# A change to a kernel

A Trainium2 kernel in raw Bass. Each change is traced through the code before it is run; then its result is given, and at the end why.

## The inputs

From the reference program:

~~~python
kernel_name = 'mk_seq_preln_d1_jaxref_r4_a006e2'
~~~

The reference program's inputs, by name, type and shape:

~~~text
L0_attn_x: float32 [2, 2048, 256]
L0_attn_wq: float32 [256, 256]
L0_attn_bq: float32 [256]
L0_attn_wk: float32 [256, 256]
L0_attn_bk: float32 [256]
L0_attn_wv: float32 [256, 256]
L0_attn_bv: float32 [256]
L0_attn_wo: float32 [256, 256]
L0_attn_bo: float32 [256]
L0_attn_w3d: float32 [3, 256]
L0_attn_b3d: float32 [3]
L0_ffn_gate_w: float32 [8, 256]
L0_ffn_gate_bias: float32 [8]
L0_ffn_w1: float32 [8, 256, 256]
L0_ffn_w3: float32 [8, 256, 256]
L0_ffn_w2: float32 [8, 256, 256]
L0_ffn_sw1: float32 [512, 256]
L0_ffn_sw3: float32 [512, 256]
L0_ffn_sw2: float32 [256, 512]
~~~

## The kernel

This version passes the check below. Parts that the changes do not touch are left out, as marked.

~~~python
import concourse.bass as bass
from concourse import mybir
from contextlib import ExitStack
P = 128
NB, S, D = 2, 2048, 256
NT = NB * S // P
TB = S // P
GT = 4
GB = TB // GT
KC = D // P
NX, TOPK = 8, 2
XW = D + NX
PW = 4 + NX
MW = XW + PW
VW = 2 * XW + 2
TRI = sum(S - P * k for k in range(TB))
KR = 32
NR = P
# ... lines 19 to 24 left out
NE = 8
NG = NT // GT
NS = 512
MC = NS // P
NSLOT = NT * TOPK + NX - 1
N_CHOSEN = 19
RW = D + 6
MEAN, RSTD, FIRST, HOME, W1, DW = range(D, RW)
NYS = 4
# ... lines 34 to 44 left out
def wide_tile(T, i):
    return flat(T[:, bass.ds(i, 1), 0:XW])
def flat(ap):
    return ap.rearrange("p a n -> p (a n)")
def tile_of(T, i):
    return flat(T[:, bass.ds(i, 1), 0:D])
def attention_and_experts(nc, x, wv, bv, woT, bo, w3dT, b3d, gateT, gate_bias, wT, sw13T, sw2T, out):
# ... lines 52 to 57 left out
    outer = ExitStack()
    X = outer.enter_context(nc.sbuf_tensor("X", [P, NT, XW], f32))
    st1 = outer.enter_context(nc.sbuf_tensor("st1", [P, NT, 6], f32))
# ... lines 61 to 72 stand in the diff
        wmv = sb("wmv", [P, KC, 2])
        M_hi = sb("M_hi", [P, KC, MW], f32r)
# ... lines 75 to 78 left out
        shift = sb("shift", [P, XW])
# ... lines 80 to 87 left out
        mv = sb("mv", [P, TB, 2])
        std = sb("std", [P, TB])
        rstd = sb("rstd", [P, TB])
        VO = sb("VO", [P, TB, VW], f32r)
# ... lines 92 to 97 left out
        terms = sb("terms", [P, TB, 9])
        t3 = sb("t3", [P, TB, 3])
# ... lines 100 to 112 stand in the diff
                return first.enter_context(nc.sbuf_tensor(name, shape, f32))
            wv_raw = early("wv_raw", [P, KC, D])
            woT_raw = early("woT_raw", [P, KC, D])
# ... lines 116 to 122 left out
        bank = [ctx.enter_context(nc.psum_tensor(f"a_bank{i}", [P, 512], f32)) for i in range(8)]
# ... lines 124 to 126 left out
        w3_ps, reach_ps = bank[3][:, 0:PW], bank[3][:, PW:PW + 3]
        wo_ps, wog_ps = bank[6], bank[7][:, 0:KC * NX]
        P_ps = bank[4][:, 0:GT * PW].rearrange("p (t c) -> p t c", t=GT)
# ... lines 130 to 135 stand in the diff
        s_wo = sem("s_wo")
        s_w3 = sem("s_w3")
# ... lines 138 to 143 left out
        s_wor = sem("s_wor")
        s_wog = sem("s_wog")
# ... lines 146 to 151 stand in the diff
        s_Mps = sem("s_Mps")
        s_const = sem("s_const")
# ... lines 154 to 161 left out
        s_std = sem("s_std")
        s_rstd = sem("s_rstd")
        s_T = sem("s_T")
        s_xth = sem("s_xth")
        s_xtl = sem("s_xtl")
        s_vps = [sem(f"s_vps{i}") for i in range(2)]
        s_pps = sem("s_pps")
        s_voh = sem("s_voh")
# ... lines 170 to 183 left out
        s_q = sem("s_q")
# ... lines 185 to 191 left out
        s_eb = sem("s_eb")
        s_acc = sem("s_acc")
        s_rd = sem("s_rd")
        s_x1 = sem("s_x1")
# ... lines 196 to 203 left out
        blocks = [(Q, kt) for Q in range(GB) for kt in range(GT * Q + GT)]
        NBLK = len(blocks)
# ... lines 206 to 225 left out
        def _(sp):
# ... lines 227 to 233 left out
            for i in range(0, NSLOT, 9):
                w = min(9, NSLOT - i)
                sp.dma_start(xs_p[:, i:i + w, :], blank[:, :].unsqueeze(1).to_broadcast([P, w, RW]))\
                  .then_inc(s_zero, 16)
            sp.wait_ge(s_zero, 128)
# ... lines 239 to 244 stand in the diff
            pool.memset(part[:, :], 0.0).then_inc(s_const, 1)
            pool.memset(eps_col[:, :], EPS).then_inc(s_const, 1)
            pool.memset(mean_of[:, :], 1.0 / D).then_inc(s_const, 1)
            pool.memset(w3_raw[:, :, 3:4], 0.0).then_inc(s_const, 1)
            pool.memset(one_zero[:, :, 0], 1.0).then_inc(s_const, 1)
            pool.memset(one_zero[:, :, 1], 0.0).then_inc(s_const, 1)
            pool.memset(blank[:, :], 0.0).then_inc(s_const, 1)
            pool.iota(no_row[:, :], pattern=[[P, NSLOT]], base=TOPK * NT * P, channel_multiplier=1,
                      allow_small_or_imprecise_dtypes=True).then_inc(s_const, 1)
            pool.wait_ge(s_const, 9)
            pool.memset(blank[:, FIRST:FIRST + 1], -1.0).then_inc(s_const, 1)
            pool.affine_select(out=ident[:, :], in_=ident[:, :], compare_op=ALU.not_equal, fill=1.0, base=0,
                               pattern=[[-1, P]], channel_multiplier=1).then_inc(s_const, 1)
            for b in range(NB):
# ... lines 259 to 264 left out
                if b == 0:
# ... lines 266 to 270 left out
                    for k in range(2):
                        pool.tensor_copy(bv_all[:, k, :, :], bv_col[:, k, :].unsqueeze(2).to_broadcast([P, KC, P]))\
# ... lines 273 to 279 stand in the diff
                    pool.wait_ge(s_e2, b * NBLK + sq_blocks.index((kt // GT, kt)) + 1 + NQ)
                    pool.affine_select(out=blk, in_=blk, compare_op=ALU.is_ge, fill=1.0e30, base=0,
                                       pattern=[[1, P]], channel_multiplier=-1).then_inc(s_diag, 1)
                    pool.wait_ge(s_diag, 2 * (b * TB + kt) + 1)
                    pool.affine_select(out=blk, in_=blk, compare_op=ALU.not_equal, fill=0.0, base=0,
                                       pattern=[[1, P]], channel_multiplier=-1).then_inc(s_diag, 1)
# ... lines 286 to 291 left out
                if b == 0:
                    pool.wait_ge(s_c, 1)
                    pool.wait_ge(s_bo, 16)
                    pool.tensor_tensor(shift[:, 0:D], shift[:, 0:D], bo_all[:, :], ALU.add).then_inc(s_shift, 1)
                    pool.wait_ge(s_shift, 1)
# ... lines 297 to 306 stand in the diff
                if b == 0:
                    pool.wait_ge(s_f, N_POS)
                group_shift(2)
                if b > 0:
                    group_shift(3)
                for kt in range(half):
# ... lines 313 to 324 stand in the diff
            act.dma_start(woT_raw[:, :, :], woT.rearrange("(c p) n -> p c n", c=KC)).then_inc(s_wo, 16)
            act.dma_start(w3_raw[:, :, 0:3], w3dT.rearrange("(c p) n -> p c n", c=KC)).then_inc(s_w3, 16)
# ... lines 327 to 333 left out
            for b in range(NB):
# ... lines 335 to 338 left out
                def group_hi(g):
                    for c in range(KC):
                        act.wait_ge(s_T, KC * (b * GB + g) + c + 1)
                        act.activation(XT_hi[:, g % 2, c, :], T_ps[g % 2][c][:, :], ACT.Copy).then_inc(s_xth, 1)
# ... lines 343 to 409 left out
                for half in halves:
# ... lines 411 to 419 left out
                    for Q in half:
                        for kt in range(GT * Q + GT):
                            blk = block_of(Q, kt)[0]
                            act.activation(blk, blk, ACT.Exp, scale=-SCALE).then_inc(s_exp, 1)
                            if n - AHEAD >= N_HI_POOL:
                                high_part(n - AHEAD)
# ... lines 426 to 432 stand in the diff
            dve.sem_inc(s_vol, GT)
            dve.sem_inc(s_e2, NQ)
            dve.sem_inc(s_x1, 2 * GT)
# ... lines 436 to 443 left out
            def first_statistics(g):
# ... lines 445 to 448 left out
                for t in range(g * GT, g * GT + GT):
                    dve.wait_ge(s_st, t + 1)
                    dve.bn_aggr(mv[:, t, :], st[:, t, :]).then_inc(s_mv, 1)
            def over_std(b, g0, n):
                tiles = slice(g0 * GT, (g0 + n) * GT)
                dve.wait_ge(s_std, b * GB + g0 + n)
# ... lines 455 to 461 stand in the diff
                    dve.tensor_tensor(XT_lo[:, g % 2, c, :], T_ps[g % 2][c][:, :],
                                      XT_hi[:, g % 2, c, :].bitcast(f32), ALU.subtract).then_inc(s_xtl, 1)
            dve.wait_ge(s_const, 11)
            dve.tensor_copy(VO[:, :, XW:XW + 2], one_zero[:, :, :]).then_inc(s_M, 1)
# ... lines 466 to 510 left out
            for b in range(NB):
# ... lines 512 to 608 left out
                def finish(Q, j):
# ... lines 610 to 619 left out
                    dve.wait_ge(s_xc, t + 1)
                    dve.scalar_tensor_tensor(out=wide_tile(X, t), in0=O_ps[Q % 2][j][:, 0:XW], scalar=rden[:, j:j + 1],
# ... lines 622 to 627 stand in the diff
                    if b + 1 < NB and 0 <= n - N_STAT <= TB:
                        statistics(b + 1, n - N_STAT)
                    if Q > 0 and kt < GT - 1:
# ... lines 631 to 640 stand in the diff
        @block.tensor
        def _(pe):
            pe.sem_inc(s_eb, NE)
            pe.wait_ge(s_const, 11)
            def group_transpose(b, g):
                G = b * GB + g
                pe.wait_ge(s_x[g], 16 * b + 16)
                for c in range(KC):
                    pe.wait_ge(s_xtl, KC * G + c + 1)
                    for j in range(GT):
                        mm = pe.transpose(T_ps[g % 2][c][:, j * P:(j + 1) * P],
                                          X[:, G * GT + j, c * P:(c + 1) * P], ident[:, :])
                    mm.then_inc(s_T, 1)
            def positions(b):
                g = GB - 1
                G = b * GB + g
# ... lines 657 to 665 left out
            def values(b, g, tiles):
                G = b * GB + g
# ... lines 668 to 722 left out
            for b in range(NB):
# ... lines 724 to 763 left out
                first = len(halves[0])
                need = {(0, 0): 2, (1, 0): 3, (1, GT): 4, (2, 0): 6, (2, 2 * GT): 7, (3, 3 * GT): 8}
                for n, (Q, kt) in enumerate(sq_blocks):
# ... lines 767 to 774 left out
                    pe.matmul(Q_ps[n % NQ][:, 0:w], KTl[0:NR, key], QT[0:NR, q0:q0 + w], start=False, stop=True)\
                      .then_inc(s_q, 1)
                    if Q == first - 1 and N_FIRST + kt < len(TURNS):
                        turn(N_FIRST + kt)
                for n, (Q, kt) in enumerate(blocks):
# ... lines 780 to 785 stand in the diff
                    q0 = max(kt, GT * Q)
                    for qt in range(q0, GT * Q + GT):
                        j = qt - GT * Q
                        if kt == 0:
                            pe.wait_ge(s_x1, b * TB + GT * Q + j + 1)
# ... lines 791 to 795 left out
                        mm = pe.matmul(O_ps[Q % 2][j][:, 0:XW + 2], E_lo[:, n % NE, cols], VO[:, kt, 0:XW + 2],
                                       start=False, stop=(kt == qt))
                        if kt == qt and j < GT - 1:
                            mm.then_inc(s_acc, 1)
                    mm.then_inc(s_eb, 1)
    with ExitStack() as ctx:
        def sb(name, shape, dt=f32):
# ... lines 803 to 811 stand in the diff
        pick = [sb(f"pick{k}", [P, NT, NX]) for k in range(TOPK)]
        tmp = sb("tmp", [P, NT, NX])
        chosen = sb("chosen", [P, NT, NX], bf16)
        red = sb("red", [P, NT])
        red2 = sb("red2", [P, NT])
        biased = sb("biased", [P, NT, NX])
# ... lines 818 to 824 stand in the diff
        home = sb("home", [P, NSLOT])
# ... lines 826 to 851 stand in the diff
            with nc.sbuf_tensor("W_lo", [P, KC, NX, 3 * D], f32r) as W_lo:
# ... lines 853 to 889 stand in the diff
        s_T = sem("f_T")
        s_xth = sem("f_xth")
        s_xtl = sem("f_xtl")
        s_g = sem("f_g")
        s_u = sem("f_u")
        s_sg = sem("f_sg")
        s_hf = sem("f_hf")
        s_hh = sem("f_hh")
        s_hl = sem("f_hl")
        s_hu = sem("f_hu")
        s_z = sem("f_z")
        s_zf = sem("f_zf")
        s_r = sem("f_r")
        s_ex = sem("f_ex")
        s_cnt = sem("f_cnt")
        s_slot = sem("f_slot")
# ... lines 906 to 909 left out
        s_wr = sem("f_wr")
        s_wrh = sem("f_wrh")
# ... lines 912 to 924 left out
        s_yst = [sem(f"f_yst{i}") for i in range(NYS)]
        s_yg = [sem(f"f_yg{g}") for g in range(NG)]
        s_meta = sem("f_meta")
        s_mt = sem("f_mt")
        s_y = sem("f_y")
# ... lines 930 to 935 stand in the diff
        def group_to_add(n):
            return {2: [0], 3: [1], 4: [2], 5: [3, 4], 6: [5], 7: [6]}.get(n - MC * HALF, [])
        def pairs_to_add(n):
            return {1: [0], 2: [1], 3: [2], 4: [3, 4], 5: [5], 6: [6], 7: [7]}.get(n - MC * HALF, [])
        def rows_back(v):
            return 16 * len(range(v, NSLOT, NYS))
        block = ctx.enter_context(nc.Block())
        @block.sync
# ... lines 944 to 951 stand in the diff
            sp.wait_ge(s_T, KC * HALF)
            for g in range(NG):
                sp.wait_ge(s_sc[g], 16 * TOPK * GT)
            for k in range(4):
                sp.dma_start(XS[:, k, :], xs_p[:, k, :]).then_inc(s_xs[k], 16)
# ... lines 957 to 962 left out
            for g in range(NG):
                for k in range(TOPK):
                    sp.dma_start(YG[:, g * GT:(g + 1) * GT, k, :],
                                 ys_p[:, k * NT + g * GT:k * NT + (g + 1) * GT, :]).then_inc(s_yg[g], 16)
            for g in range(NG):
                for t in range(g * GT, g * GT + GT):
                    sp.wait_ge(s_y, t + 1)
                    sp.dma_start(out_v[:, t, :], X[:, t, 0:D]).then_inc(s_out, 16)
# ... lines 971 to 1000 stand in the diff
                                        in_=X[:, t, 0:RW], in_offset=None).then_inc(s_sc[t // GT], 16)
            pool.wait_ge(s_home, 1)
            pool.wait_ge(s_slot, 1)
# ... lines 1004 to 1027 left out
            for i in range(NSLOT):
# ... lines 1029 to 1032 left out
                pool.indirect_dma_start(out=ys, out_offset=bass.IndirectOffsetOnAxis(ap=to_row[:, i:i + 1], axis=0),
                                        in_=YS[:, i % NYS, :], in_offset=None).then_inc(s_yst[i % NYS], 16)
# ... lines 1035 to 1041 stand in the diff
                    act.wait_ge(s_T, KC * G + c + 1)
                    act.activation(XT_hi[:, place(G), c, :], T_ps[c][:, :], ACT.Copy).then_inc(s_xth, 1)
# ... lines 1044 to 1048 left out
            def chunk_hi(n):
                act.wait_ge(s_hf, n + 1)
                if n >= 2:
                    act.wait_ge(s_hu, n - 1)
                act.activation(h_hi[:, n % 2, :], hf[:, n % 2, :], ACT.Copy).then_inc(s_hh, 1)
            def shared(groups):
                for G in groups:
# ... lines 1056 to 1075 stand in the diff
                act.activation(hT_hi[:, v, :, :], HT_ps[v][:, 0:D].rearrange("p (c n) -> p c n", c=KC), ACT.Copy)\
                   .then_inc(s_hTh, 1)
            def silu(i, v):
                act.wait_ge(s_s1, i + 1)
                act.activation(sr[:, v, :], S_ps[v][:, 0:D], ACT.Silu).then_inc(s_sr, 1)
# ... lines 1081 to 1100 left out
            group_hi(HALF)
            for v in range(NYS):
                act.wait_ge(s_yst[v], rows_back(v))
# ... lines 1104 to 1110 stand in the diff
            def normalised(out, t):
                return dve.tensor_scalar(out, tile_of(X, t), flat(mv[:, bass.ds(t, 1), 0:1]), rstd[:, bass.ds(t, 1)],
                                         ALU.subtract, ALU.mult)
            def group_xn(G):
                for j in range(GT):
                    normalised(XN[:, place(G), j, :], G * GT + j).then_inc(s_xn, 1)
            def group_lo(G):
                for c in range(KC):
# ... lines 1119 to 1124 stand in the diff
                ins.then_inc(s_r, 1)
                dve.wait_ge(s_r, step[0])
            def over_e(ap):
                return ap[:, :].unsqueeze(2).to_broadcast([P, NT, NX])
# ... lines 1129 to 1170 stand in the diff
            done(dve.tensor_scalar(n_i[:, :], upto[:, :, NT - 1], float(P - 1), None, ALU.add))
            done(dve.tensor_scalar(n_j[:, :], n_i[:, :], P.bit_length() - 1, None, ALU.logical_shift_right))
# ... lines 1173 to 1175 left out
            done(dve.tensor_tensor(base[:, :], ends[:, :], n_f[:, :], ALU.subtract))
            done(dve.tensor_scalar(base[:, :], base[:, :], float(P), None, ALU.mult))
# ... lines 1178 to 1184 stand in the diff
                done(dve.tensor_reduce(red[:, :], tmp[:, :, :], AX.X, ALU.add))
                dve.tensor_copy(slot[k][:, :], red[:, :]).then_inc(s_slot, 1)
# ... lines 1187 to 1205 left out
            def add_shared(G, z):
                if z == 0:
                    dve.wait_ge(s_z, G + 1)
                else:
                    dve.wait_ge(s_hu, MC * G + MC)
                dve.wait_ge(s_sc[G], 16 * TOPK * GT)
                xz = X[:, G * GT + 2 * z:G * GT + 2 * z + 2, 0:D]
                dve.tensor_tensor(xz, xz, Z_ps[z][:, :].rearrange("p (t n) -> p t n", t=2), ALU.add).then_inc(s_zf, 1)
# ... lines 1214 to 1225 stand in the diff
                            for g in group_to_add(n):
# ... lines 1227 to 1246 stand in the diff
            shared(range(HALF))
            def hidden_lo(i, v):
# ... lines 1249 to 1288 left out
        def _(pe):
# ... lines 1290 to 1293 left out
            def group_transpose(G):
                pe.wait_ge(s_xn, GT * G + GT)
                for c in range(KC):
                    pe.wait_ge(s_xtl, N_XTL + KC * (G - 1) + c + 1)
                    for j in range(GT):
                        mm = pe.transpose(T_ps[c][:, j * P:(j + 1) * P], XN[:, place(G), j, c * P:(c + 1) * P],
                                          ident[:, :])
                    mm.then_inc(s_T, 1)
# ... lines 1302 to 1312 left out
            def outputs(n):
                G, m = n // MC, n % MC
                pe.wait_ge(s_hl, n + 1)
                for j in range(GT):
# ... lines 1317 to 1319 left out
                    mm = three(Z_ps[j // 2][:, (j % 2) * D:(j % 2 + 1) * D], h_hi[:, n % 2, tok],
# ... lines 1321 to 1325 left out
            def shared(groups, ahead):
                for G in groups:
                    for n in range(MC * G, MC * G + MC):
                        if n not in ahead:
# ... lines 1330 to 1348 stand in the diff
            pe.wait_ge(s_zf, 2 * HALF)
            expert_reg = [pe.alloc_register(f"expert{q}") for q in range(4)]
# ... lines 1351 to 1355 left out
            def transpose_tokens(i, v, slot4, k4):
                pe.wait_ge(s_sn, i + 1)
                pe.wait_ge(s_xsl, i + 1)
                for c in range(KC):
                    mm = pe.transpose(XT_ps[v][:, c * P:(c + 1) * P], XSN[:, i % 2, c * P:(c + 1) * P], ident[:, :])
# ... lines 1361 to 1421 left out
~~~

## The check

Each version is built for the chip and then run in the instruction-level simulator with its race detector on. The run must end, and the outputs must be finite and agree with the reference within bounds. A version can fail by a data race, a semaphore race, a deadlock, NaN or inf, wrong values, a read of memory that it has not written, or a refusal by the build. The simulator fills memory that was never written with NaN and refuses most reads of bytes that still belong to an earlier tile. The race detector takes semaphore waits and drains, with what follows from them, as order. Queue order serves between TensorE's matmuls and transposes, except in the row-tile case below; on another engine it does not order a compute instruction's write after an earlier compute instruction's read, whatever the distance. It also counts as data races, when nothing orders them, two engines on one PSUM bank and 32-partition quadrant, reads included; two matmuls from different row tiles of one tiling mode into one bank and quadrant; and two Pool instructions in which different Q7 cores both read or both write the same 16 partitions, the cores being counted from each operand's start partition. A wait on an engine's compute instruction covers its earlier compute instructions. Most reads of SBUF or PSUM bytes last written under another tensor's name are refused, padding included.

## Change 1, to the kernel above

~~~diff
--- before.py
+++ after.py
@@ -61,12 +61,40 @@
     mv1 = outer.enter_context(nc.sbuf_tensor("mv1", [P, NT, 2], f32))
     ident = outer.enter_context(nc.sbuf_tensor("ident", [P, P], f32))
     eps_col = outer.enter_context(nc.sbuf_tensor("eps_col", [P, 1], f32))
+    std1 = outer.enter_context(nc.sbuf_tensor("std1", [P, NT], f32))
+    rstd1 = outer.enter_context(nc.sbuf_tensor("rstd1", [P, NT], f32))
     table = outer.enter_context(nc.sbuf_tensor("table", [P, 1], f32))
+    before = outer.enter_context(nc.sbuf_tensor("before", [P, P], bf16))
+    ones_b = outer.enter_context(nc.sbuf_tensor("ones_b", [P, P], bf16))
+    one8 = outer.enter_context(nc.sbuf_tensor("one8", [P, NX], f32))
+    keep = outer.enter_context(nc.sbuf_tensor("keep", [P, NX, NT], f32))
+    rank = outer.enter_context(nc.sbuf_tensor("rank", [P, NX], f32))
+    tile_id = outer.enter_context(nc.sbuf_tensor("tile_id", [P, NSLOT], f32))
+    with ExitStack() as first:
+        XT_hi = first.enter_context(nc.sbuf_tensor("XT_hi", [P, 2, KC, GT * P], f32r))
+        XT_lo = first.enter_context(nc.sbuf_tensor("XT_lo", [P, 2, KC, GT * P], f32r))
+    with ExitStack() as first:
+        QT = first.enter_context(nc.sbuf_tensor("QT", [P, S], f32r))
+        KTh = first.enter_context(nc.sbuf_tensor("KTh", [P, S], f32r))
+        KTl = first.enter_context(nc.sbuf_tensor("KTl", [P, S], f32r))
+    def whole_and_low(name, shape):
+        with nc.sbuf_tensor(name + "_raw", shape, f32) as raw:
+            pass
+        return raw, outer.enter_context(nc.sbuf_tensor(name + "_lo", shape, f32r))
+    sw13_hi = outer.enter_context(nc.sbuf_tensor("sw13_hi", [P, KC, 2 * NS], f32r))
+    sw13_raw, sw13_lo = whole_and_low("sw13", [P, KC, 2 * NS])
+    sw2_hi = outer.enter_context(nc.sbuf_tensor("sw2_hi", [P, MC, D], f32r))
+    sw2_raw, sw2_lo = whole_and_low("sw2", [P, MC, D])
+    with ExitStack() as first:
+        XN = first.enter_context(nc.sbuf_tensor("XN2", [P, 2, GT, D], f32))
+        XT2_hi = first.enter_context(nc.sbuf_tensor("XT2_hi", [P, 2, KC, GT * P], f32r))
+        XT2_lo = first.enter_context(nc.sbuf_tensor("XT2_lo", [P, 2, KC, GT * P], f32r))
     with ExitStack() as ctx:
         def sb(name, shape, dt=f32):
             return ctx.enter_context(nc.sbuf_tensor(name, shape, dt))
         def sem(name):
             return ctx.enter_context(nc.semaphore(name))
+        E = sb("E", [P, TRI])
         w3_raw = sb("w3_raw", [P, KC, PW])
         mean_of = sb("mean_of", [P, P])
         wst = sb("wst", [P, KC, 6])
@@ -100,13 +128,6 @@
         t3b = sb("t3b", [P, TB, 3])
         nrm = sb("nrm", [P, TB, 2])
         nrm2 = sb("nrm2", [P, TB, 2, 2])
-        with ExitStack() as first:
-            XT_hi = first.enter_context(nc.sbuf_tensor("XT_hi", [P, 2, KC, GT * P], f32r))
-            XT_lo = first.enter_context(nc.sbuf_tensor("XT_lo", [P, 2, KC, GT * P], f32r))
-        QT = sb("QT", [P, S], f32r)
-        KTh = sb("KTh", [P, S], f32r)
-        KTl = sb("KTl", [P, S], f32r)
-        E = sb("E", [P, TRI])
         rden = sb("rden", [P, GT])
         with ExitStack() as first:
             def early(name, shape):
@@ -130,6 +151,7 @@
         F_ps = bank[4:8]
         O_ps = (bank[4:8], bank[0:4])
         Q_ps = bank[0:4]
+        N_ps = bank[4:6]
         s_x = [sem(f"s_x_group{g}") for g in range(GB)]
         s_zero = sem("s_zero")
         s_wv = sem("s_wv")
@@ -146,6 +168,16 @@
         s_wogr = sem("s_wogr")
         s_xg = sem("s_xg")
         s_st1 = sem("s_st1")
+        s_mv1 = sem("s_mv1")
+        s_std1 = sem("s_std1")
+        s_rstd1 = sem("s_rstd1")
+        s_xn0 = sem("s_xn0")
+        s_t0 = sem("s_t0")
+        s_h0 = sem("s_h0")
+        s_lgc = sem("s_lgc")
+        s_w = [sem(f"s_w{k}") for k in range(2)]
+        s_shi = sem("s_shi")
+        s_const2 = sem("s_const2")
         s_wc = sem("s_wc")
         s_w3m = sem("s_w3m")
         s_w3c = sem("s_w3c")
@@ -239,6 +271,9 @@
             sp.dma_start(xs_p[:, :, HOME:HOME + 1], no_row[:, :].unsqueeze(2), allow_slow_non_contiguous=True)\
               .then_inc(s_zero, 16)
             sp.wait_ge(s_zero, 144)
+            sp.wait_ge(s_q, NB * NBLK)
+            sp.dma_start(sw13_raw[:, :, :], sw13T.rearrange("(c p) n -> p c n", p=P)).then_inc(s_w[0], 16)
+            sp.dma_start(sw2_raw[:, :, :], sw2T.rearrange("(c p) n -> p c n", p=P)).then_inc(s_w[1], 16)
         @block.gpsimd
         def _(pool):
             pool.memset(ident[:, :], 0.0).then_inc(s_const, 1)
@@ -273,7 +308,7 @@
                             .then_inc(s_bv, 1)
                 def add_shift(tiles):
                     for t in tiles:
-                        pool.tensor_tensor(wide_tile(X, b * TB + t), wide_tile(X, b * TB + t), shift[:, :], ALU.add)\
+                        pool.tensor_tensor(tile_of(X, b * TB + t), tile_of(X, b * TB + t), shift[:, 0:D], ALU.add)\
                             .then_inc(s_xc, 1)
                 def diagonal(kt):
                     blk = E[:, off(kt):off(kt) + P]
@@ -297,10 +332,6 @@
                 pool.wait_ge(s_st, TB * (b + 1))
                 def group_shift(g):
                     pool.wait_ge(s_T, KC * ((b * GB + g) + 1))
-                    if g < GB - 1:
-                        pool.wait_ge(s_voh, b * TB + g * GT + GT)
-                    else:
-                        pool.wait_ge(s_xg, b + 1)
                     add_shift(range(g * GT, g * GT + GT))
                 group_shift(0)
                 group_shift(1)
@@ -313,12 +344,36 @@
                     diagonal(kt)
                 if b == 0:
                     group_shift(3)
+                pool.wait_ge(s_voh, b * TB + TB - GT)
+                pool.wait_ge(s_xg, b + 1)
+                logits = X[:, b * TB:(b + 1) * TB, D:XW]
+                pool.tensor_tensor(logits, logits, shift[:, D:XW].unsqueeze(1).to_broadcast([P, TB, NX]), ALU.add)\
+                    .then_inc(s_lgc, 1)
                 for n in range(NE):
                     high_part(n)
                 for kt in range(half, TB):
                     diagonal(kt)
                 for n in range(NE, N_HI_POOL):
                     high_part(n)
+                if b == 0:
+                    pool.memset(before[:, :], 1.0).then_inc(s_const2, 1)
+                    pool.memset(ones_b[:, :], 1.0)
+                    pool.memset(one8[:, :], 1.0)
+                    pool.memset(keep[:, :, 1:NT], 1.0)
+                    pool.memset(keep[:, :, 0:1], 0.0)
+                    pool.iota(rank[:, :], pattern=[[-1, NX]], base=NX, channel_multiplier=0,
+                              allow_small_or_imprecise_dtypes=True)
+                    pool.iota(tile_id[:, :], pattern=[[1, NSLOT]], base=0, channel_multiplier=0,
+                              allow_small_or_imprecise_dtypes=True)
+                    pool.wait_ge(s_const2, 1)
+                    pool.affine_select(out=before[:, :], in_=before[:, :], compare_op=ALU.is_gt, fill=0.0, base=0,
+                                       pattern=[[1, P]], channel_multiplier=-1)
+            pool.wait_ge(s_eb, (NB - 1) * NBLK + NE + blocks.index((GB - 1, GT)))
+            for w, (raw, hi, lo) in enumerate(((sw13_raw, sw13_hi, sw13_lo), (sw2_raw, sw2_hi, sw2_lo))):
+                pool.wait_ge(s_w[w], 16)
+                pool.tensor_copy(hi[:, :, :], raw[:, :, :]).then_inc(s_shi, 1)
+                pool.wait_ge(s_shi, w + 1)
+                pool.tensor_tensor(lo[:, :, :], raw[:, :, :], hi[:, :, :].bitcast(f32), ALU.subtract)
         @block.scalar
         def _(act):
             act.dma_start(wv_raw[:, :, :], wv.rearrange("(c p) n -> p c n", c=KC)).then_inc(s_wv, 16)
@@ -426,7 +481,11 @@
                             n += 1
                 for n in range(NBLK - AHEAD, NBLK):
                     high_part(n)
-            act.activation(table[:, :], eps_col[:, :], ACT.Sqrt)
+            act.wait_ge(s_mv1, TB)
+            act.activation(std1[:, 0:TB], mv1[:, 0:TB, 1], ACT.Sqrt, bias=eps_col[:, 0:1]).then_inc(s_std1, 1)
+            for c in range(KC):
+                act.wait_ge(s_t0, c + 1)
+                act.activation(XT2_hi[:, 0, c, :], N_ps[c][:, :], ACT.Copy).then_inc(s_h0, 1)
         @block.vector
         def _(dve):
             dve.sem_inc(s_xtl, 2 * KC)
@@ -455,7 +514,7 @@
                 dve.reciprocal(rstd[:, tiles], std[:, tiles]).then_inc(s_rstd, n)
             def aggregate(t):
                 dve.wait_ge(s_st1, t + 1)
-                dve.bn_aggr(mv1[:, t, :], st1[:, t, :])
+                dve.bn_aggr(mv1[:, t, :], st1[:, t, :]).then_inc(s_mv1, 1)
             def group_lo(b, g):
                 for c in range(KC):
                     dve.wait_ge(s_xth, KC * (b * GB + g) + c + 1)
@@ -622,6 +681,7 @@
                                              in1=wide_tile(X, t), op0=ALU.mult, op1=ALU.add).then_inc(s_x1, 1)
                     dve.wait_ge(s_x1, t + 1 + 2 * GT)
                     dve.bn_stats(st1[:, t, :], tile_of(X, t)).then_inc(s_st1, 1)
+                dve.wait_ge(s_lgc, b + 1)
                 for n, (Q, kt) in enumerate(blocks):
                     if n >= N_LO:
                         split_lo(n)
@@ -631,10 +691,23 @@
                         finish(Q - 1, kt)
                         if kt == GT - 2:
                             finish(Q - 1, kt + 1)
+                if b + 1 == NB:
+                    dve.wait_ge(s_std1, 1)
+                    dve.reciprocal(rstd1[:, 0:TB], std1[:, 0:TB]).then_inc(s_rstd1, 1)
+                    dve.wait_ge(s_rstd1, 1)
+                    dve.wait_ge(s_mv1, TB)
+                    for j in range(GT):
+                        dve.tensor_scalar(XN[:, 0, j, :], tile_of(X, j), mv1[:, j, 0:1], rstd1[:, j:j + 1],
+                                          ALU.subtract, ALU.mult).then_inc(s_xn0, 1)
                 for j in range(GT):
                     finish(GB - 1, j)
                     if b + 1 < NB and j == 1:
                         group_lo(b + 1, 0)
+                    if b + 1 == NB and j == 1:
+                        for c in range(KC):
+                            dve.wait_ge(s_h0, c + 1)
+                            dve.tensor_tensor(XT2_lo[:, 0, c, :], N_ps[c][:, :], XT2_hi[:, 0, c, :].bitcast(f32),
+                                              ALU.subtract)
                 if b + 1 < NB:
                     over_std(b + 1, 0, GB)
             aggregate(NT - 1)
@@ -780,6 +853,14 @@
                     if b + 1 < NB and n == NBLK - 1:
                         pe.wait_ge(s_x1, b * TB + 2 * GT + GT * (GB - 1))
                         group_transpose(b + 1, 0)
+                    if b + 1 == NB and n == NBLK - 3:
+                        pe.wait_ge(s_x1, b * TB + 2 * GT + GT * (GB - 1))
+                        pe.wait_ge(s_xn0, GT)
+                        for c in range(KC):
+                            for j in range(GT):
+                                mm = pe.transpose(N_ps[c][:, j * P:(j + 1) * P], XN[:, 0, j, c * P:(c + 1) * P],
+                                                  ident[:, :])
+                            mm.then_inc(s_t0, 1)
                     pe.wait_ge(s_el, b * NBLK + n + 1)
                     if (Q, kt) == (1, 0):
                         pe.wait_ge(s_e2, (b + 1) * NBLK + NQ)
@@ -803,9 +884,26 @@
             return ctx.enter_context(nc.sbuf_tensor(name, shape, dt))
         def sem(name):
             return ctx.enter_context(nc.semaphore(name))
-        mv = mv1
-        std = sb("std2", [P, NT])
-        rstd = sb("rstd2", [P, NT])
+        mv, std, rstd = mv1, std1, rstd1
+        XT_hi, XT_lo = XT2_hi, XT2_lo
+        with ExitStack() as first:
+            first.enter_context(nc.sbuf_tensor("rows_turned", [P, 3, 2 * KC * GT * P], f32))
+            sg = first.enter_context(nc.sbuf_tensor("sg", [P, 2, GT * P], f32))
+            h_hi = first.enter_context(nc.sbuf_tensor("h_hi", [P, 2, GT * P], f32r))
+            with nc.sbuf_tensor("hf", [P, 2, GT * P], f32) as hf:
+                pass
+            h_lo = first.enter_context(nc.sbuf_tensor("h_lo", [P, 2, GT * P], f32r))
+        XS = sb("XS", [P, 4, RW])
+        XSN = sb("XSN", [P, 2, D])
+        sr = sb("sr", [P, 2, D])
+        hr = sb("hr", [P, 2, D])
+        hT_hi = sb("hT_hi", [P, 2, KC, P], f32r)
+        hT_lo = sb("hT_lo", [P, 2, KC, P], f32r)
+        XST_hi = sb("XST_hi", [P, 2, KC, P], f32r)
+        XST_lo = sb("XST_lo", [P, 2, KC, P], f32r)
+        sb("rest", [P, 3 * 512 - 4 * 6])
+        YS = sb("YS", [P, NYS, D])
+        sb("rest2", [P, 4 * 512])
         gbias = sb("gbias", [P, NX])
         logit = sb("logit", [P, NT, NX])
         score = sb("score", [P, NT, NX])
@@ -818,7 +916,6 @@
         slot_e = sb("slot_e", [P, NT, NX])
         total = sb("total", [P, NX, NT])
         upto = sb("upto", [P, NX, NT])
-        keep = sb("keep", [P, NX, NT])
         passed = sb("passed", [P, NSLOT, NX])
         is_first = sb("is_first", [P, NSLOT])
         back = sb("back", [P, NSLOT])
@@ -826,26 +923,13 @@
         to_row = sb("to_row", [P, NSLOT], u32)
         by_weight = sb("by_weight", [P, NSLOT])
         slot = [sb(f"slot{k}", [P, NT], u32) for k in range(TOPK)]
-        rank = sb("rank", [P, NX])
-        before = sb("before", [P, P], bf16)
-        ones_b = sb("ones_b", [P, P], bf16)
-        one8 = sb("one8", [P, NX])
         n_i = sb("n_i", [P, NX], i32)
         n_j = sb("n_j", [P, NX], i32)
         n_f = sb("n_f", [P, NX])
         ends = sb("ends", [P, NX])
         base = sb("base", [P, NX])
-        tile_id = sb("tile_id", [P, NSLOT])
         which = sb("which", [P, NSLOT])
         expert = sb("expert", [P, NSLOT], i32)
-        def whole_and_low(name, shape):
-            with nc.sbuf_tensor(name + "_raw", shape, f32) as raw:
-                pass
-            return raw, sb(name + "_lo", shape, f32r)
-        sw13_hi = sb("sw13_hi", [P, KC, 2 * NS], f32r)
-        sw13_raw, sw13_lo = whole_and_low("sw13", [P, KC, 2 * NS])
-        sw2_hi = sb("sw2_hi", [P, MC, D], f32r)
-        sw2_raw, sw2_lo = whole_and_low("sw2", [P, MC, D])
         with nc.sbuf_tensor("W_hi", [P, KC, NX, 3 * D], f32r) as W_hi:
             with nc.sbuf_tensor("W_raw", [P, KC, NX, 3 * D], f32) as W_raw:
                 pass
@@ -853,37 +937,12 @@
                 pass
         YG = sb("YG", [P, NT, TOPK, D])
         sb("W_rest", [P, 2 * KC * NX * 3 * D - NT * TOPK * D])
-        with ExitStack() as first:
-            def early(name, shape, dt=f32):
-                return first.enter_context(nc.sbuf_tensor(name, shape, dt))
-            XN = early("XN2", [P, 2, GT, D])
-            sg = early("sg", [P, 2, GT * P])
-            h_hi = early("h_hi", [P, 2, GT * P], f32r)
-            with nc.sbuf_tensor("hf", [P, 2, GT * P], f32) as hf:
-                pass
-            h_lo = early("h_lo", [P, 2, GT * P], f32r)
-            XT_hi = early("XT2_hi", [P, 2, KC, GT * P], f32r)
-            XT_lo = early("XT2_lo", [P, 2, KC, GT * P], f32r)
-        XS = sb("XS", [P, 4, RW])
-        XSN = sb("XSN", [P, 2, D])
-        YS = sb("YS", [P, NYS, D])
-        sr = sb("sr", [P, 2, D])
-        hr = sb("hr", [P, 2, D])
-        hT_hi = sb("hT_hi", [P, 2, KC, P], f32r)
-        hT_lo = sb("hT_lo", [P, 2, KC, P], f32r)
-        XST_hi = sb("XST_hi", [P, 2, KC, P], f32r)
-        XST_lo = sb("XST_lo", [P, 2, KC, P], f32r)
-        sb("rest", [P, 7 * 512 - 4 * 6 - 2 * NSLOT])
         bank = [ctx.enter_context(nc.psum_tensor(f"bank{i}", [P, 512], f32)) for i in range(8)]
-        C_ps = bank[6:8]
+        C_ps = (bank[1][:, 0:NT * NX], bank[1][:, NT * NX:2 * NT * NX])
         T_ps, G_ps, U_ps, Z_ps = bank[0:2], bank[2:4], bank[4:6], bank[6:8]
         XT_ps, S_ps, HT_ps, Y_ps = bank[0:2], bank[2:4], bank[4:6], bank[6:8]
-        s_const = sem("f_const")
         s_gate = sem("f_gate")
-        s_w = [sem(f"f_w{k}") for k in range(2)]
         s_home = sem("f_home")
-        s_shi = sem("f_shi")
-        s_slo = sem("f_slo")
         s_std = sem("f_std")
         s_rstd = sem("f_rstd")
         s_xn = sem("f_xn")
@@ -930,6 +989,7 @@
         s_yy = sem("f_yy")
         s_out = sem("f_out")
         N_XTL = KC
+        N_EARLY = 3
         HALF = 6
         def place(G):
             return G % 2 if G < HALF else (G - HALF) % 2
@@ -944,8 +1004,6 @@
         def _(sp):
             sp.dma_start(gbias[:, :], gate_bias.rearrange("(a n) -> a n", a=1).to_broadcast([P, NX]))\
               .then_inc(s_gate, 16)
-            sp.dma_start(sw13_raw[:, :, :], sw13T.rearrange("(c p) n -> p c n", p=P)).then_inc(s_w[0], 16)
-            sp.dma_start(sw2_raw[:, :, :], sw2T.rearrange("(c p) n -> p c n", p=P)).then_inc(s_w[1], 16)
             for e in range(NX):
                 sp.dma_start(W_raw[:, :, e, :], wT[e, :, :].rearrange("(c p) n -> p c n", p=P))\
                   .then_inc(s_wr, 16)
@@ -971,30 +1029,9 @@
             sp.wait_ge(s_out, 16 * NT)
         @block.gpsimd
         def _(pool):
-            def const(ins):
-                ins.then_inc(s_const, 1)
-            const(pool.memset(before[:, :], 1.0))
-            const(pool.memset(ones_b[:, :], 1.0))
-            const(pool.memset(one8[:, :], 1.0))
-            const(pool.memset(keep[:, :, 1:NT], 1.0))
-            const(pool.memset(keep[:, :, 0:1], 0.0))
-            const(pool.iota(rank[:, :], pattern=[[-1, NX]], base=NX, channel_multiplier=0,
-                            allow_small_or_imprecise_dtypes=True))
-            const(pool.iota(tile_id[:, :], pattern=[[1, NSLOT]], base=0, channel_multiplier=0,
-                            allow_small_or_imprecise_dtypes=True))
-            pool.wait_ge(s_const, 7)
-            const(pool.affine_select(out=before[:, :], in_=before[:, :], compare_op=ALU.is_gt, fill=0.0, base=0,
-                                     pattern=[[1, P]], channel_multiplier=-1))
             pool.wait_ge(s_r, 1)
             pool.iota(X[:, :, HOME], pattern=[[P, NT]], base=P * NT, channel_multiplier=1,
                       allow_small_or_imprecise_dtypes=True).then_inc(s_home, 1)
-            for c in range(KC):
-                pool.wait_ge(s_shi, c + 1)
-                pool.tensor_tensor(sw13_lo[:, c, :], sw13_raw[:, c, :], sw13_hi[:, c, :].bitcast(f32), ALU.subtract)\
-                    .then_inc(s_slo, 1)
-            pool.wait_ge(s_shi, KC + 1)
-            pool.tensor_tensor(sw2_lo[:, :, :], sw2_raw[:, :, :], sw2_hi[:, :, :].bitcast(f32), ALU.subtract)\
-                .then_inc(s_slo, 1)
             def scatter(t, k):
                 pool.indirect_dma_start(out=xs,
                                         out_offset=bass.IndirectOffsetOnAxis(ap=slot[k][:, t:t + 1], axis=0),
@@ -1035,7 +1072,8 @@
         @block.scalar
         def _(act):
             act.sem_inc(s_ys, 2)
-            act.activation(std[:, :], mv[:, :, 1], ACT.Sqrt, bias=eps_col[:, 0:1]).then_inc(s_std, 1)
+            act.sem_inc(s_xth, KC)
+            act.activation(std[:, TB:NT], mv[:, TB:NT, 1], ACT.Sqrt, bias=eps_col[:, 0:1]).then_inc(s_std, 1)
             act.activation(table[:, :], eps_col[:, :], ACT.Exp)
             def group_hi(G):
                 for c in range(KC):
@@ -1056,20 +1094,16 @@
                     for n in range(MC * G, MC * G + MC):
                         gate_silu(n)
                         chunk_hi(n)
-                        if n % MC == 2 and G + 1 in groups:
+                        if n % MC == (3 if G == 0 else 2) and G + 1 in groups:
                             group_hi(G + 1)
-                        if n < KC * NX:
-                            act.activation(W_hi[:, n % KC, n // KC, :], W_raw[:, n % KC, n // KC, :],
+                        w = n - MC
+                        if w == 0:
+                            act.wait_ge(s_wr, 16 * NX)
+                        if 0 <= w < KC * NX:
+                            act.activation(W_hi[:, w % KC, w // KC, :], W_raw[:, w % KC, w // KC, :],
                                            ACT.Copy).then_inc(s_wrh, 1)
             act.wait_ge(s_r, 3)
             act.activation(tmp[:, :, :], logit[:, :, :], ACT.Exp).then_inc(s_ex, 1)
-            group_hi(0)
-            act.wait_ge(s_w[0], 16)
-            for c in range(KC):
-                act.activation(sw13_hi[:, c, :], sw13_raw[:, c, :], ACT.Copy).then_inc(s_shi, 1)
-            act.wait_ge(s_w[1], 16)
-            act.activation(flat(sw2_hi), flat(sw2_raw), ACT.Copy).then_inc(s_shi, 1)
-            act.wait_ge(s_wr, 16 * NX)
             shared(range(HALF))
             def hidden_hi(i, v):
                 act.wait_ge(s_hT, i + 1)
@@ -1104,7 +1138,8 @@
             shared(range(HALF, NG))
         @block.vector
         def _(dve):
-            dve.sem_inc(s_xtl, KC)
+            dve.sem_inc(s_xtl, 2 * KC)
+            dve.sem_inc(s_xn, GT)
             dve.sem_inc(s_xsl, 2)
             dve.sem_inc(s_hTl, 2)
             dve.sem_inc(s_hr, 2)
@@ -1119,6 +1154,16 @@
                     dve.wait_ge(s_xth, KC * G + c + 1)
                     dve.tensor_tensor(XT_lo[:, place(G), c, :], T_ps[c][:, :], XT_hi[:, place(G), c, :].bitcast(f32),
                                       ALU.subtract).then_inc(s_xtl, 1)
+            def hidden_whole(n):
+                dve.wait_ge(s_sg, n + 1)
+                dve.wait_ge(s_u, n + 1)
+                if n >= 2:
+                    dve.wait_ge(s_hu, n - 1)
+                dve.tensor_tensor(hf[:, n % 2, :], U_ps[n % 2][:, :], sg[:, n % 2, :], ALU.mult).then_inc(s_hf, 1)
+            def hidden_low(n):
+                dve.wait_ge(s_hh, n + 1)
+                dve.tensor_tensor(h_lo[:, n % 2, :], hf[:, n % 2, :], h_hi[:, n % 2, :].bitcast(f32),
+                                  ALU.subtract).then_inc(s_hl, 1)
             step = [0]
             def done(ins):
                 step[0] += 1
@@ -1129,42 +1174,47 @@
             def over_t(ap):
                 return ap[:, :].unsqueeze(1).to_broadcast([P, NT, NX])
             dve.wait_ge(s_std, 1)
-            dve.reciprocal(rstd[:, :], std[:, :]).then_inc(s_rstd, 1)
+            dve.reciprocal(rstd[:, TB:NT], std[:, TB:NT]).then_inc(s_rstd, 1)
             dve.wait_ge(s_rstd, 1)
             done(dve.tensor_tensor(logit[:, :, :], X[:, :, D:XW], over_e(rstd), ALU.mult))
             done(dve.tensor_reduce(red[:, :], logit[:, :, :], AX.X, ALU.max))
             done(dve.tensor_tensor(logit[:, :, :], logit[:, :, :], over_e(red), ALU.subtract))
-            group_xn(0)
             dve.tensor_copy(X[:, :, MEAN], mv[:, :, 0]).then_inc(s_cols, 1)
             dve.tensor_copy(X[:, :, RSTD], rstd[:, :]).then_inc(s_cols, 1)
             dve.wait_ge(s_gate, 16)
-            dve.wait_ge(s_const, 8)
             dve.wait_ge(s_ex, 1)
             done(dve.tensor_reduce(red[:, :], tmp[:, :, :], AX.X, ALU.add))
             done(dve.reciprocal(red2[:, :], red[:, :]))
             done(dve.tensor_tensor(score[:, :, :], tmp[:, :, :], over_e(red2), ALU.mult))
             done(dve.tensor_tensor(biased[:, :, :], score[:, :, :], over_t(gbias), ALU.add))
-            group_lo(0)
             for k in range(TOPK):
                 done(dve.tensor_reduce(red[:, :], biased[:, :, :], AX.X, ALU.max))
                 done(dve.tensor_tensor(tmp[:, :, :], biased[:, :, :], over_e(red), ALU.is_equal))
+                if k == 0:
+                    hidden_whole(0)
                 done(dve.tensor_tensor(tmp[:, :, :], tmp[:, :, :], over_t(rank), ALU.mult))
+                if k == 1:
+                    hidden_low(1)
                 done(dve.tensor_reduce(red2[:, :], tmp[:, :, :], AX.X, ALU.max))
                 done(dve.tensor_tensor(pick[k][:, :, :], over_t(rank), over_e(red2), ALU.is_equal))
                 if k + 1 < TOPK:
+                    hidden_low(0)
                     dve.tensor_scalar(X[:, :, FIRST], red2[:, :], -1.0, float(NX), ALU.mult, ALU.add).then_inc(s_cols, 1)
                     dve.wait_ge(s_cols, 3)
                     done(dve.scalar_tensor_tensor(out=biased[:, :, :], in0=pick[k][:, :, :], scalar=-3.0e38,
                                                   in1=biased[:, :, :], op0=ALU.mult, op1=ALU.add))
+                    hidden_whole(1)
             done(dve.tensor_tensor(chosen[:, :, :], pick[0][:, :, :], pick[1][:, :, :], ALU.add))
             assert step[0] == N_CHOSEN
+            hidden_whole(2)
             for k, out in ((1, X[:, :, W1]), (0, X[:, :, DW])):
                 done(dve.tensor_tensor(tmp[:, :, :], pick[k][:, :, :], score[:, :, :], ALU.mult))
                 done(dve.tensor_reduce(out, tmp[:, :, :], AX.X, ALU.add))
             done(dve.tensor_tensor(X[:, :, DW], X[:, :, DW], X[:, :, W1], ALU.subtract))
+            hidden_low(2)
             dve.wait_ge(s_cols, 3)
             dve.wait_ge(s_cnt, 1)
-            done(dve.tensor_copy(total[:, :, :], C_ps[1][:, 0:NT * NX].rearrange("p (t e) -> p e t", t=NT)))
+            done(dve.tensor_copy(total[:, :, :], C_ps[1].rearrange("p (t e) -> p e t", t=NT)))
             flat3 = [ap[:, :, :].rearrange("p e t -> p (e t)") for ap in (keep, total, upto)]
             done(dve.tensor_tensor_scan(out=flat3[2], data0=flat3[0], data1=flat3[1], initial=0.0,
                                         op0=ALU.mult, op1=ALU.add))
@@ -1178,7 +1228,7 @@
             done(dve.tensor_tensor(upto[:, :, :], upto[:, :, :], total[:, :, :], ALU.subtract))
             done(dve.tensor_tensor(upto[:, :, :], upto[:, :, :],
                                    base[:, :].unsqueeze(2).to_broadcast([P, NX, NT]), ALU.add))
-            done(dve.tensor_tensor(slot_e[:, :, :], C_ps[0][:, 0:NT * NX].rearrange("p (t e) -> p t e", t=NT),
+            done(dve.tensor_tensor(slot_e[:, :, :], C_ps[0].rearrange("p (t e) -> p t e", t=NT),
                                    upto[:, :, :].rearrange("p e t -> p t e"), ALU.add))
             for k in range(TOPK):
                 done(dve.tensor_tensor(tmp[:, :, :], pick[k][:, :, :], slot_e[:, :, :], ALU.mult))
@@ -1214,12 +1264,8 @@
             def shared(groups):
                 for G in groups:
                     for n in range(MC * G, MC * G + MC):
-                        dve.wait_ge(s_sg, n + 1)
-                        dve.wait_ge(s_u, n + 1)
-                        if n >= 2:
-                            dve.wait_ge(s_hu, n - 1)
-                        dve.tensor_tensor(hf[:, n % 2, :], U_ps[n % 2][:, :], sg[:, n % 2, :],
-                                          ALU.mult).then_inc(s_hf, 1)
+                        if n >= N_EARLY:
+                            hidden_whole(n)
                         if n == MC:
                             slot_experts()
                         if G >= HALF:
@@ -1227,20 +1273,20 @@
                                 add_routed(g)
                             for g in pairs_to_add(n):
                                 add_pairs(g)
-                        dve.wait_ge(s_hh, n + 1)
-                        dve.tensor_tensor(h_lo[:, n % 2, :], hf[:, n % 2, :],
-                                          h_hi[:, n % 2, :].bitcast(f32), ALU.subtract).then_inc(s_hl, 1)
-                        if n < KC * NX:
-                            dve.wait_ge(s_wrh, n + 1)
-                            dve.tensor_tensor(W_lo[:, n % KC, n // KC, :], W_raw[:, n % KC, n // KC, :],
-                                              W_hi[:, n % KC, n // KC, :].bitcast(f32), ALU.subtract)\
+                        if n >= N_EARLY:
+                            hidden_low(n)
+                        w = n - MC
+                        if 0 <= w < KC * NX:
+                            dve.wait_ge(s_wrh, w + 1)
+                            dve.tensor_tensor(W_lo[:, w % KC, w // KC, :], W_raw[:, w % KC, w // KC, :],
+                                              W_hi[:, w % KC, w // KC, :].bitcast(f32), ALU.subtract)\
                                .then_inc(s_wrl, 1)
                         if n % MC == 0 and G - 1 in groups:
                             add_shared(G - 1, 0)
                             add_shared(G - 1, 1)
                         if n % MC == 1 and G + 1 in groups:
                             group_xn(G + 1)
-                        if n % MC == 2 and G + 1 in groups:
+                        if n % MC == (3 if G == 0 else 2) and G + 1 in groups:
                             group_lo(G + 1)
                 add_shared(groups[-1], 0)
                 add_shared(groups[-1], 1)
@@ -1330,19 +1376,21 @@
                             products(n)
                         if n > MC * groups[0]:
                             outputs(n - 1)
-                        if n % MC == 2 and G + 1 in groups:
+                        if n == 2:
+                            counts()
+                        if n % MC == (3 if G == 0 else 2) and G + 1 in groups:
+                            if G == 0:
+                                pe.wait_ge(s_slot, 1)
                             group_transpose(G + 1)
                 outputs(MC * groups[-1] + MC - 1)
-            group_transpose(0)
-            pe.wait_ge(s_slo, 2)
+            def counts():
+                pe.wait_ge(s_r, N_CHOSEN)
+                rhs = chosen[:, :, :].rearrange("p t e -> p (t e)")
+                pe.matmul(C_ps[0], before[:, :], rhs, start=True, stop=True)
+                pe.matmul(C_ps[1], ones_b[:, :], rhs, start=True, stop=True).then_inc(s_cnt, 1)
+            pe.sem_inc(s_T, KC)
             products(0)
             products(1)
-            pe.wait_ge(s_slo, 3)
-            pe.wait_ge(s_const, 8)
-            pe.wait_ge(s_r, N_CHOSEN)
-            rhs = chosen[:, :, :].rearrange("p t e -> p (t e)")
-            pe.matmul(C_ps[0][:, 0:NT * NX], before[:, :], rhs, start=True, stop=True)
-            pe.matmul(C_ps[1][:, 0:NT * NX], ones_b[:, :], rhs, start=True, stop=True).then_inc(s_cnt, 1)
             shared(range(HALF), (0, 1))
             pe.wait_ge(s_slot, 3)
             pe.wait_ge(s_wrl, KC * NX)
~~~

### Trace

1. Hunks in diff order.
- Outer stack: adds `std1`, `rstd1`, gating constants, XT/QT/KT regions, shared weights and `XN`/`XT2_*`. `E` becomes the first inner tensor.
- Phase 1 PSUM and semaphores: `N_ps = bank[4:6]`, plus `s_mv1` to `s_const2`.
- SP: two weight DMAs after `s_q`.
- Pool: D-only shift, two waits removed, one logits add (`s_lgc`), constants, weight split.
- ACT tail: `std1` and the `XT2_hi` copies. DVE: `s_mv1`, `s_lgc`, `XN`, `XT2_lo`. PE: group 0 transposes at block `NBLK - 3`.
- Phase 2: aliases, re-laid row buffers, `C_ps` in bank 1, constants and splits removed, credits on `s_xth`, `s_xtl`, `s_xn`, `s_T`, hidden chunks 0 to 2 inside gating, weight split delayed by MC, counts at n = 2.

2. Aliases in the outer stack. `XT_hi` and `XT_lo` take 8192 B each. `QT`, `KTh`, `KTl` take 8192 each from the same base. `sw13_hi` is 2·1024·4 = 8192 over `QT`, `sw13_raw`/`sw13_lo` lie over `KTh`, and `sw2_hi` plus `sw2_raw` (4096 + 4096) over `KTl`. Can the DMA overwrite a live key? `sp.wait_ge(s_q, NB * NBLK)` asks for 80, the last of 2·40 score products. The earlier reads that made `KTl` precede those products, and XT readers precede `QT`. The old contents are dead.

3. Weight split on Pool. The wait is 40 + 8 + 28 = 76 of at most 88 on `s_eb`, reachable without Pool. `s_w[w]` at 16 covers each DMA. `tensor_copy(hi...)` increments `s_shi`, and `pool.wait_ge(s_shi, w + 1)` precedes the in-place subtraction, elementwise on one name pair. All operands are SBUF, legal for Pool. The low part has no increment, so its readers rest on the boundary between blocks, as does `mv1` in the passing code, whose last `bn_aggr` also had no increment. The boundary's code is not printed.

4. Shift. Do the removed waits `s_voh` and `s_xg` leave a race? `add_shift` now touches only columns 0:D. Their readers are transposes, covered by `s_T`, and statistics, covered by `s_st`. Logit columns are added once after `s_voh >= b*16+12` and `s_xg >= b+1`, the strongest of the old waits. `finish` reads the wide tile, and `dve.wait_ge(s_lgc, b + 1)` stands before the blocks loop. Pool reaches that add after half the diagonals, which need `s_e2`; the printed DVE blocks loop produces no `s_e2`, so its increments lie in lines left out ahead of it. No cycle appears in printed code.

5. `XN` over `E`. `E` is 17408 words. `XN[:,0]` is words 0 to 1023, `XT2_hi[:,0]` 2048 to 3071, `XT2_lo[:,0]` 4096 to 5119: scores of key tiles 0, 1 and 2 with queries below 1408, thus Q ≤ 2. DVE writes `XN` after its whole block loop. Its own reads are covered by waiting on its `s_rstd1`. ACT's reads are covered by `s_std1`, issued after all `high_part`. Pool's high parts feed `split_lo`, whose wait is in left-out lines. The write is ordered.

6. Does that create a deadlock? ACT waits `s_mv1 >= 16`; tiles of batch 0 are aggregated by `finish` (call left out) before batch 1 ends. PE at n = 37 waits `s_x1 >= 16+8+12 = 36`, which is 8 credits and 28 finishes, reached by kt = 2 of Q = 3. It then waits `s_xn0 >= 4`. DVE must pass `split_lo(39)`, needing slot 31 of the eight-slot ring, and PE has already finished block 36. The cycle does not close. `finish(3,0)` needs block 36 and `finish(3,1)` block 37, after the transposes; the `s_h0` wait comes later, fed by ACT from `s_t0`.

7. PSUM in this place. Q = 3 accumulates in banks 0 to 3; `N_ps` is banks 4 and 5, last used by Q = 2. The 36 on `s_x1` covers those DVE reads. ACT reads bank c after `s_t0`, and DVE after `s_h0 >= c+1`. When DVE reads bank 4, ACT is on bank 5. The rule on bank and quadrant in the Trainium skill's PSUM page is kept.

8. ACT writes `XT2_hi` over its own earlier `E` reads: `s_t0` follows `s_xn0`, which follows `s_std1`. `XN2`, `XT2_hi` and `XT2_lo` are each written under the name later read, and nothing writes `E` afterwards.

9. Phase 2 layout. `rows_turned` is 6144 words, exactly `XN` plus both XT2. Then `XS` 1048, seven buffers of 512, `rest` 1512: 6144. `YS` 1024 lies on `sg`, and `rest2` 2048 on `h_hi` and `h_lo`. XS loads wait `s_T >= 12`: credit 2 plus five groups of 2. XSN follows XS. `XST_hi` now overlays XT[1]; its writer needs the token transpose, which PE issues after the shared products of groups 0 to 5. For groups 6 and 7, `XT_hi[0]` overlays `hr` and `hT_hi`; where PE issues transpose 6 relative to the last expert product is left out. ACT waits every `s_yst` before writing `sg`, closing the YS overlap.

10. Space. Phase 2 moves tensors outward while the old peak already held the 9216-word early region; the total is unchanged. Phase 1 grows by about 2 KiB, from constants now outer. Its full total cannot be formed from printed lines.

11. Gating interleave. PE issues products 0 and 1, then `outputs(0)`. DVE steps: 3, 4, 5, 1, 5, 1 = 19, matching `N_CHOSEN`. ACT, after `s_r >= 3`, does silu 0; DVE `hidden_whole(0)` feeds `chunk_hi(0)`, then `hidden_low(0)`, whole 1, low 1. PE then runs products(2), outputs(1), and `counts` waits 19. DVE reaches 19 before `hidden_whole(2)`, whose `s_hu >= 1` comes from outputs(0). `hidden_low(2)` needs `s_hh` 3, met by ACT without any later DVE step. `N_EARLY` skips exactly those three.

12. Bank 1. Both counts are 256 columns. The second start clears bits, not data, and neither group is open. PE waits `s_slot >= 1` before transposing group 1; by then DVE has read both halves. For n = 3 PE needs `s_xn >= 8`: credit 4 plus `group_xn(1)` at n = 1. ACT waits `s_T` 3 and 4, and DVE `s_xth` 3 and 4. PE's `s_xtl` waits of 3 and 4 are met by credit 4. All three engines use the same n = 3 condition.

13. Last trips. W splits run w = 0 to 15 at n = 4 to 19, within 24 chunks, so `s_wrl` reaches 16. `std[:, TB:NT]` and the phase 1 half cover all 32 tiles before `over_e(rstd)`. The removed `s_const` waits go with constants now made in phase 1; `before` keeps `pool.wait_ge(s_const2, 1)` between memset and select.

14. Weighing. No printed line yields a fault. What remains is unseen, phase 1 space and the placement of transpose 6 among it. The riskiest new access is DVE writing `XN` over `E`, closed by `dve.wait_ge(s_std1, 1)` with `dve.wait_ge(s_rstd1, 1)`. The forecast is that the version passes.

Verdict before the run: it passes the check (chance of passing: 77 in 100).

### Result

The version passed the check. It also gave the right result on a Trainium2 chip.

## Why change 1 passed

A near version read memory that it had not written, or went out of bounds:

~~~text
RuntimeError: Attempt to read data for sbuf tensor YS (id: 85) accessed memory that's potentially conflicting with
  - XT2_hi (line 90, 
~~~

From that version to this one:

~~~diff
--- before.py
+++ after.py
@@ -896,5 +896,4 @@
         XS = sb("XS", [P, 4, RW])
         XSN = sb("XSN", [P, 2, D])
-        YS = sb("YS", [P, NYS, D])
         sr = sb("sr", [P, 2, D])
         hr = sb("hr", [P, 2, D])
@@ -903,5 +902,7 @@
         XST_hi = sb("XST_hi", [P, 2, KC, P], f32r)
         XST_lo = sb("XST_lo", [P, 2, KC, P], f32r)
-        sb("rest", [P, 7 * 512 - 4 * 6])
+        sb("rest", [P, 3 * 512 - 4 * 6])
+        YS = sb("YS", [P, NYS, D])
+        sb("rest2", [P, 4 * 512])
         gbias = sb("gbias", [P, NX])
         logit = sb("logit", [P, NT, NX])
~~~

The place that could break is `YS` in the re-laid row buffers. In words per partition from their common base, `XN` is 0–2047, `XT2_hi` 2048–4095, `XT2_lo` 4096–6143 and `sg` 6144–7167.

The near version put `YS` after `XS` and `XSN`, at 1560–2583. Its last 536 words shared bytes with `XT2_hi[:, 0]`. ACT issues `group_hi(HALF)`, which writes that half, before its loop `act.wait_ge(s_yst[v], rows_back(v))`. So a read of `YS` can meet bytes last written as `XT2_hi`. The message names exactly that pair; that the reader is the last scatters is likely.

Here `sb("rest", [P, 3 * 512 - 4 * 6])` carries the stack to 1048 + 7·512 + 1512 = 6144, so `YS` coincides with `sg`. After the expert phase, `sg` is next written by `shared(range(HALF, NG))`, which ACT reaches after all the `s_yst` waits.

Before the change, `YS` covered 1560–2583 over `XN[:, 1]` and `sg`, clear of `XT2_hi`, and the same wait protected `sg`.

The rule comes from the check and the message: most reads of bytes last written under another tensor's name are refused. The chip ran the passing version correctly; the near one on a chip is not run.

The trace in hindsight. Step 9 decided it: it summed the buffers to 6144, set `YS` on `sg` and cited the `s_yst` waits. Step 14 ranked `XN` over `E` as riskier, though the near version failed on `YS`.

False in step 6: "needing slot 31 of the eight-slot ring"; it is block 31, in slot 39 mod 8 = 7. Step 9's "`XT_hi[0]` overlays `hr` and `hT_hi`" leaves out 24 words of `sr` (2048–2071). Its "For groups 6 and 7" is false for group 7: `place(7)` is 1, so that group writes `XT_hi[1]` (3072–4095), over the end of `hT_hi`, `hT_lo` and most of `XST_hi`; only group 6 uses `XT_hi[0]`.

Steps 3 (block boundary), 4 (`s_e2`), 5 (`split_lo`'s wait), 9 (transpose 6) and 10 (phase 1 space) rested on left-out lines. The pass settles that the build had room and that the checker found no fault in the others.

To carry over. When buffers are re-laid over regions of an earlier use that returns later, compute each offset and check that the first rewrite of the shared bytes comes after the wait on the buffer's last read, not merely near it.
